# A change to a kernel

A Trainium2 kernel in raw Bass. Each change is traced through the code before it is run; then its result is given, and at the end why.

## The inputs

From the reference program:

~~~python
kernel_name = 'mk_metaformer_d2_conv_nchw96_r2_c54151'
~~~

The reference program's inputs, by name, type and shape:

~~~text
x: float32 [16, 48, 64, 64]
L0_conv_dw_w: float32 [4, 48, 1, 3, 3]
L0_conv_dw_b: float32 [4, 48]
L0_conv_pw_w: float32 [4, 48, 48, 1, 1]
L0_conv_pw_b: float32 [4, 48]
L0_conv_router_w: float32 [4, 48]
L0_conv_router_b: float32 [4]
L0_ffn_W1: float32 [192, 48]
L0_ffn_b1: float32 [192]
L0_ffn_W2: float32 [48, 192]
L0_ffn_b2: float32 [48]
L1_conv_ln_w: float32 [48]
L1_conv_ln_b: float32 [48]
L1_conv_in_w: float32 [4, 192, 48]
L1_conv_conv_w: float32 [4, 96, 4]
L1_conv_conv_b: float32 [4, 96]
L1_conv_xp_w: float32 [4, 38, 96]
L1_conv_dt_w: float32 [4, 96, 6]
L1_conv_dt_b: float32 [4, 96]
L1_conv_A_log: float32 [4, 96, 16]
L1_conv_Dp: float32 [4, 96]
L1_conv_out_w: float32 [4, 48, 96]
L1_ffn_W1: float32 [192, 48]
L1_ffn_b1: float32 [192]
L1_ffn_W2: float32 [48, 192]
L1_ffn_b2: float32 [48]
~~~

## The kernel

This version passes the check below. Parts that the changes do not touch are left out, as marked.

~~~python
from contextlib import ExitStack
import numpy as np
import concourse.bass as bass
from concourse import mybir
F32 = mybir.dt.float32
F16 = mybir.dt.float16
BF16 = mybir.dt.bfloat16
F8 = mybir.dt.float8e5
ALU = mybir.AluOpType
ACT = mybir.ActivationFunctionType
AXX = mybir.AxisListType.X
B, C, H, W = 16, 48, 64, 64
R = 2 * C
PX = H * W
PAIRS = B // 2
CH = 512
NCH = PX // CH
ROWS = CH // W
E = 4
TAPS = 9
HP = H + 2
HID = 4 * C
GRP = 32
GB = 4
NG = GRP // GB
ST = GRP * 2
QH = H // 2
L = QH * QH
DI = 2 * C
NS = 16
KC = 4
PADL = KC - 1
DG = 128 // NS
G = DI // DG
BLK = 32
NB = DI // BLK
GPB = BLK // DG
QUADS = 4
UNITS = 2 * QUADS
DT_SLOT = 4
OUT_SLOT = 8
LAG = 3
ACT_TAPS, DVE_TAPS, PE_TAPS = (0, 1, 2), (3, 4, 5), (6, 7, 8)
LN_DEPTH = 4
WA = 4 * R
ARENA = 31760
WS = KC + 3
SM = TAPS + 2
def program(nc, a):
    ctx = ExitStack()
    def sb(name, shape, dt=F32):
        return ctx.enter_context(nc.sbuf_tensor(name, shape, dt))
    def sem(name):
        return ctx.enter_context(nc.semaphore(name))
    with ctx:
# ... lines 56 to 84 left out
        small = sb("small", [DI, 2, WS])
# ... lines 86 to 104 left out
        arena = sb("arena", [128, ARENA])
        top = [0]
        def cut(rows, n, dt=F32, at=None):
            if at is None:
                at = top[0]
                top[0] += n
            v = arena[0:rows, at:at + n]
            return v if dt == F32 else v.bitcast(dt)
# ... lines 113 to 141 left out
        xip = cut(DI, PADL + L + 1)
# ... lines 143 to 148 left out
        du = two_of(cut(DI, 2 * L))
        at_parts = top[0]
        parts = [cut(DI, L, BF16) for _ in range(3)]
        cv = cut(DI, L, at=at_parts + 2 * L)
# ... lines 153 to 160 left out
        ps = ctx.enter_context(nc.psum_tensor("ps", [128, 8, 512], F32))
        def two(b, rows=128):
            return ps[0:rows, b:b + 2, :].rearrange("p b n -> p (b n)")
        const_in = sem("const_in")
# ... lines 165 to 182 left out
        expert_ready = sem("expert_ready")
        conv_ready = sem("conv_ready")
        gelu_ready = sem("gelu_ready")
        pw_ready = sem("pw_ready")
        mixed = sem("mixed")
        fc1_ready = sem("fc1_ready")
        hf_ready = sem("hf_ready")
        hr_ready = sem("hr_ready")
        h8_ready = sem("h8_ready")
        fc2_ready = sem("fc2_ready")
        yf_ready = sem("yf_ready")
        ffn_done = sem("ffn_done")
        centre_ready = sem("centre_ready")
        half_products = sem("half_products")
        pix_ps = sem("pix_ps")
        pix_act = sem("pix_act")
        pix_dve = sem("pix_dve")
        ln_act = sem("ln_act")
        ln_dve = sem("ln_dve")
        cen_ps = sem("cen_ps")
        wa_in = sem("wa_in")
        wo_in = sem("wo_in")
        w_cur = sem("w_cur")
        pads = sem("pads")
        inproj = sem("inproj")
        xip_ready = sem("xip_ready")
        sz_ready = sem("sz_ready")
        conv1 = sem("conv1")
        xi_ready = sem("xi_ready")
        dt_ready = sem("dt_ready")
        bc_evac = sem("bc_evac")
        bc_out = sem("bc_out")
        b_in = sem("b_in")
        c_in = sem("c_in")
        soft_act = sem("soft_act")
        soft_dve = sem("soft_dve")
        split_act = sem("split_act")
        split_dve = sem("split_dve")
        split_pool = sem("split_pool")
        sp_in = [sem("sp_in0"), sem("sp_in1")]
        taps_step = sem("taps_step")
        prods_ready = sem("prods_ready")
        first_taps = sem("first_taps")
        conv_done = sem("conv_done")
        mo_copied = sem("mo_copied")
        mo_added = sem("mo_added")
        skip_ready = sem("skip_ready")
        dbc_ready = sem("dbc_ready")
        ubc_ready = sem("ubc_ready")
        da_ready = sem("da_ready")
        bu_ready = sem("bu_ready")
        h_ready = sem("h_ready")
        pr_ready = sem("pr_ready")
        y_acc = sem("y_acc")
        yd_ready = sem("yd_ready")
# ... lines 238 to 249 left out
        CONST_IN = 16 * len(loads)
        ONE = 1
        T_IN, C_COL, T_ROW, C_ROW, T_NORM, T_OUT, C_INVH, T_BACK, C_INVW = range(9)
        NCR = GRP * R // 512
        SIZE = {s: NG for s in range(9)}
        SIZE[C_ROW] = NCR
        BY_ACT = [T_IN, C_COL, T_ROW, C_ROW, T_NORM, C_INVH, T_BACK]
        PS_PAIR = sum(SIZE.values())
        ACT_PAIR = sum(SIZE[s] for s in BY_ACT)
        def ps_before(s):
            return sum(SIZE[t] for t in range(s))
        def act_before(s):
            return sum(SIZE[t] for t in BY_ACT if t < s)
        IN_ORDER = (NG // 2,) + tuple(c for c in range(NG) if c != NG // 2)
        centre_ps = ps[:, NG // 2, GB * R:(GB + 1) * R]
        (D_SUMS, D_MASKED, _, D_CENTRED2, _, D_VAR2, D_NORMED2, _) = range(1, 9)
        A_SQUARE = 1
        (A_LOG_V, A_LOG_S, A_RSTD, A_ROOT, A_SQUARE2, _, A_LOG2, A_RSTD2) = range(NG + 1, NG + 9)
        LN_DVE, LN_ACT = 8, NG + 8
        CHAIN = 39
        SPL = 16 * 3 * NB
        def flat(t):
            return t.rearrange("p g r -> p (g r)")
        def image(t):
            return t.rearrange("p (h w) -> p h w", w=W)
        def tap_source(t, k):
            dy, dx = divmod(k, 3)
            return padded[:, t * ROWS + dy:t * ROWS + dy + ROWS, dx:dx + W]
        def scan_units(eng, piece, early, unit):
            early(0, 0)
            for slot in range(G):
                piece(slot, 0, 0)
            early(0, 1)
            unit(0, 0, None, (0, 1), (1, 0))
            with eng.Fori(0, QUADS - 2) as q:
                unit(q, 1, (q, 0), (q + 1, 0), (q + 1, 1))
                unit(q + 1, 0, (q, 1), (q + 1, 1), (q + 2, 0))
            q = QUADS - 2
            unit(q, 1, (q, 0), (q + 1, 0), (q + 1, 1))
            unit(q + 1, 0, (q, 1), (q + 1, 1), None)
            unit(q + 1, 1, (q + 1, 0), None, None)
        def settled(eng):
            eng.nop(nofuse=True)
        block = ctx.enter_context(nc.Block())
        @block.sync
        def _(sync):
            for counter in (ffn_done, mo_ready, mo_copied, mo_added):
                sync.sem_inc(counter, ONE)
            sync.sem_inc(conv1, KC * ONE)
            sync.sem_inc(out_stored, 16 * ONE)
            for dst, name in loads:
                sync.dma_start(dst, a[name]).then_inc(const_in, 16)
            sync.dma_start(xin[:], a["x"][0]).then_inc(x_in, 16)
            sync.dma_start(wa[:], a["wa"][0]).then_inc(wa_in, 16)
            def pair(p, last):
                with sync.Fori(0, QUADS) as q:
                    for i in range(2):
                        v = p * UNITS + q * 2 + i
                        sync.wait_ge(bc_evac, v + 1)
                        sync.dma_start(a["bc"][i], bc_rows).then_inc(bc_out, 16)
                        if i == 1:
                            sync.dma_start(wa[:], a["wa"][q + 1]).then_inc(wa_in, 16)
                        for k in range(3):
                            if k < 2:
                                sync.wait_ge(split_act, v * 4 + 2 * k + 2)
                            else:
                                sync.wait_ge(split_pool, v * 2 + 2)
                            for b in range(NB):
                                sync.dma_start(
                                    sp[k * BLK:(k + 1) * BLK, i, b].rearrange("p t n -> p (t n)"),
                                    parts[k][b * BLK:(b + 1) * BLK, :]).then_inc(sp_in[i], 16)
                            if k == 0:
                                sync.wait_ge(bc_out, (v + 1) * 16)
                                for mat, row, arrived in ((bmat, 0, b_in), (cmat, NS, c_in)):
                                    sync.dma_start(mat[:, i, :], a["bc"][i][row:row + NS, :]
                                                   .rearrange("(o s) n -> o s n", o=1)
                                                   .broadcast_to([DG, NS, L])).then_inc(arrived, 16)
                        if i == 1:
                            sync.wait_ge(mo_ready, v - 1 + ONE)
                            sync.dma_start(wo[:], a["wo"][q]).then_inc(wo_in, 16)
                if not last:
                    sync.wait_ge(pix_ps, p * PS_PAIR + ps_before(C_INVW))
                    sync.dma_start(xin[:], a["x"][p + 1]).then_inc(x_in, 16)
                for j in range(NCH):
                    sync.wait_ge(ffn_done, p * 2 * NCH + NCH + j + 1 + ONE)
                    sync.dma_start(a["out"][p][:, j * CH:(j + 1) * CH],
                                   x[:, j * CH:(j + 1) * CH]).then_inc(out_stored, 16)
            with sync.Fori(0, PAIRS - 1) as p:
                pair(p, False)
            pair(PAIRS - 1, True)
            sync.wait_ge(out_stored, 16 * NCH * PAIRS + 16 * ONE)
            sync.wait_ge(wa_in, 16 * (PAIRS * QUADS + 1))
        @block.tensor
        def _(pe):
# ... lines 344 to 347 left out
            pe.wait_ge(setup_dve, 1)
            def norm_mean(n, j, src, depth, first):
                if not (first and j < depth):
                    pe.wait_ge(normed, n - depth + 1)
                pe.matmul(ps[0:R, j % depth, :], centre[:], src[:, j * CH:(j + 1) * CH],
                          start=True, stop=True).then_inc(centred, 1)
            def norm_var(n, j, depth, first):
                pe.wait_ge(squared, n + 1)
                if not (first and j < depth):
                    pe.wait_ge(logged, n - depth + 1)
                pe.matmul(ps[0:R, depth + j % depth, :], average[:], sq[:, j % depth, :],
                          start=True, stop=True).then_inc(averaged, 1)
# ... lines 360 to 388 left out
            def turn(src, rows_in, rows_out, ready):
                for c in range(NG):
                    ready(c)
                    for g in range(GB):
                        mm = pe.transpose(ps[0:rows_out, c, g * rows_in:(g + 1) * rows_in],
                                          src(c * GB + g), ident[0:rows_in, 0:rows_in])
                    mm.then_inc(pix_ps, 1)
            def transform(src, mat, ready):
                for c in range(NG):
                    ready(c)
                    for g in range(GB):
                        mm = pe.matmul(ps[0:R, c, g * 128:(g + 1) * 128], src(c * GB + g), mat[:],
                                       start=True, stop=True)
                    mm.then_inc(pix_ps, 1)
            with pe.Fori(0, PAIRS) as p:
                pe.wait_ge(ffn_done, p * 2 * NCH + ONE)
                pe.wait_ge(x_in, (p + 1) * 16)
                n0 = p * 3 * NCH
# ... lines 407 to 434 left out
                for n, c in enumerate(IN_ORDER):
                    pe.wait_ge(ffn_done, p * 2 * NCH + c + 1 + ONE)
                    for g in range(GB):
                        px = (c * GB + g) * 128
# ... lines 439 to 445 left out
                def by_half(step):
                    def ready(c):
                        if c % (NG // 2) == 0:
                            pe.wait_ge(ln_dve, p * LN_DVE + step + c // (NG // 2))
                    return ready
                def all_by_act(stage):
                    def ready(c):
                        if c == 0:
                            pe.wait_ge(pix_act, p * ACT_PAIR + act_before(stage))
                    return ready
# ... lines 456 to 465 left out
                def input_product(q, i, k):
                    for c in range(2):
                        mm = pe.matmul(ps[0:DI, 6 + c, :], wa[:, (2 * k + i) * R:(2 * k + i + 1) * R],
                                       xq[:, bass.ds(q * L + c * 512, 512)], start=True, stop=True)
                    mm.then_inc(inproj, 1)
                def early(q, i):
                    if i == 0:
                        pe.wait_ge(wa_in, (p * QUADS + q + 1) * 16)
                    input_product(q, i, 0)
                def piece(slot, q, i):
                    v = p * UNITS + q * 2 + i
                    if slot == 0:
                        pe.wait_ge(xip_ready, v + 1)
                        input_product(q, i, 1)
                    if slot == DT_SLOT:
                        pe.wait_ge(w_cur, (v + 1) * 3)
                        pe.wait_ge(sz_ready, v + 1)
                        pe.wait_ge(xi_ready, v + 1)
                        for c in range(2):
                            mm = pe.matmul(ps[:, 6 + c, :], wdt[:, i, :], xi[:, i, c * 512:(c + 1) * 512],
                                           start=True, stop=True)
                        mm.then_inc(dt_ready, 1)
                def states(v, m):
                    pe.wait_ge(pr_ready, v * G + m + 1)
                    for c in range(2):
                        mm = pe.matmul(ps[0:DI, c, :], gather[:, m, :], pr[:, m % LAG, c * 512:(c + 1) * 512],
                                       start=(m == 0), stop=(m == G - 1))
                    mm.then_inc(y_acc, 1)
                def project(v, q, i):
                    pe.wait_ge(wo_in, (p * QUADS + q + 1) * 16)
                    pe.wait_ge(yz_ready, v + 1)
                    for c in range(2):
                        mm = pe.matmul(ps[0:R, 6 + c, :], wo[:, i, :], yz[:, c * 512:(c + 1) * 512],
                                       start=True, stop=True)
                    mm.then_inc(mo_ready, 1)
                def unit(q, i, before, after, then):
# ... lines 502 to 504 left out
                    for m in range(G):
# ... lines 506 to 530 left out
                        if m == OUT_SLOT and before:
                            if after:
                                pe.wait_ge(bc_evac, v + 2)
                            else:
                                pe.wait_ge(mo_added, p * QUADS + q + ONE)
                            project(v - 1, *before)
                        if m == G - 1 and then:
                            if not before:
                                pe.wait_ge(bc_evac, v + 2)
                            elif i == 1:
                                pe.wait_ge(mo_copied, p * QUADS + q + 1 + ONE)
                            else:
                                pe.wait_ge(mo_added, p * QUADS + q + ONE)
                            early(*then)
                def early_or_first(q, i):
                    if i == 1:
                        pe.wait_ge(bc_evac, p * UNITS + 1)
                    early(q, i)
                scan_units(pe, piece, early_or_first, unit)
                v = (p + 1) * UNITS - 1
                for m in range(G - LAG, G):
                    states(v, m)
                pe.wait_ge(mo_copied, (p + 1) * QUADS + ONE)
                project(v, QUADS - 1, 1)
                pe.wait_ge(mo_added, (p + 1) * QUADS + ONE)
                turn(lambda g: col[:, g * 128:(g + 1) * 128], R, 128, lambda c: None)
                transform(lambda g: xd[:, g, :], dct_i,
# ... lines 558 to 564 left out
        def _(act):
# ... lines 566 to 569 left out
            act.wait_ge(setup_dve, 1)
            def square(n, j, depth, first):
                act.wait_ge(centred, n + 1)
                if not (first and j < depth):
                    act.wait_ge(averaged, n - depth + 1)
                act.activation(sq[:, j % depth, :], ps[0:R, j % depth, :], ACT.Square).then_inc(squared, 1)
            def inv_std(n, j, e, depth, first):
                act.wait_ge(averaged, n + 1)
                if not (first and j < depth):
                    act.wait_ge(rstd_ready, n - depth + 1)
                act.activation(lnv[:, j % depth, :], ps[0:R, depth + j % depth, :], ACT.Ln,
                               bias=eps[0:R, e:e + 1]).then_inc(logged, 1)
                act.wait_ge(logged, n + 1)
                if not (first and j < depth):
                    act.wait_ge(normed, n - depth + 1)
                act.activation(rstd[:, j % depth, :], lnv[:, j % depth, :], ACT.Exp,
                               scale=-0.5).then_inc(rstd_ready, 1)
            def ffn(p, layer):
                n0 = p * 3 * NCH + (1 + layer) * NCH
                f0 = p * 2 * NCH + layer * NCH
                for t in range(NCH + 2):
# ... lines 591 to 594 left out
                    if 0 <= t - 2 < NCH:
# ... lines 596 to 599 left out
                        act.activation(hf[:, j % 2, :], ps[:, 4:7, :].rearrange("p b n -> p (b n)"),
                                       ACT.Copy).then_inc(hf_ready, 1)
            def evac(p, stage, dst, rows, cols):
                for c in range(SIZE[stage]):
                    act.wait_ge(pix_ps, p * PS_PAIR + ps_before(stage) + c + 1)
                    act.activation(dst[:, c * cols:(c + 1) * cols], ps[0:rows, c, 0:cols],
                                   ACT.Copy).then_inc(pix_act, 1)
            def evac_turned(p, stage, dst):
                turned = dst[:].rearrange("p (v u) -> p u v", u=W)
                for c in range(NG):
                    act.wait_ge(pix_ps, p * PS_PAIR + ps_before(stage) + c + 1)
                    act.activation(turned[:, 2 * GB * c:2 * GB * (c + 1), :],
                                   ps[0:R, c, :].rearrange("p (u v) -> p u v", v=W),
                                   ACT.Copy).then_inc(pix_act, 1)
            with act.Fori(0, PAIRS) as p:
                act.wait_ge(ffn_done, p * 2 * NCH + ONE)
                settled(act)
                exp_table()
# ... lines 618 to 623 left out
                act.wait_ge(logit_max, p + 1)
                act.activation(rt[:, 1, :], rt[:, 0, :], ACT.Exp, bias=rs[:, 0:1]).then_inc(exps_ready, 1)
                act.preload_act_table(ACT.Gelu)
                act.wait_ge(expert_ready, p + 1)
                for t in range(NCH + 3):
                    if t < NCH:
                        if t >= 4:
                            act.wait_ge(first_taps, (p * NCH + t - 3) * 2)
                        for k in ACT_TAPS:
                            act.activation(image(prods[:, t % 4, k, :]), tap_source(t, k), ACT.Copy,
                                           scale=sel_small[:, k:k + 1]).then_inc(prods_ready, 1)
                    if t >= 3:
                        j = t - 3
# ... lines 637 to 639 left out
                        act.activation(gel[:, j % 2, :], taps[:, j % 4, :], ACT.Gelu,
                                       bias=sel_small[:, TAPS:TAPS + 1]).then_inc(gelu_ready, 1)
                exp_table()
                ffn(p, 0)
                chunk = lambda t, c: flat(t)[:, c * GB * R:(c + 1) * GB * R]
                for n, c in enumerate(IN_ORDER):
                    act.wait_ge(pix_ps, p * PS_PAIR + ps_before(T_IN) + n + 1)
                    act.activation(chunk(pix, c), ps[:, c, 0:GB * R], ACT.Copy).then_inc(pix_act, 1)
                    act.activation(chunk(pix2, c), ps[:, c, 0:GB * R], ACT.Square).then_inc(ln_act, 1)
                l0 = p * LN_ACT
                d0 = p * LN_DVE
                halves = lambda t: [flat(t)[:, h * GRP * R // 2:(h + 1) * GRP * R // 2] for h in range(2)]
                act.wait_ge(ln_dve, d0 + D_SUMS)
                act.activation(nrm[:, 1, :], nrm[:, 0, :], ACT.Ln, bias=eps[:, 0:1],
                               scale=1.0 / C).then_inc(ln_act, 1)
                act.activation(nrm[:, 3, :], nrm[:, 0, :], ACT.Ln).then_inc(ln_act, 1)
                act.wait_ge(ln_act, l0 + A_LOG_V)
                act.activation(nrm[:, 2, :], nrm[:, 1, :], ACT.Exp, scale=-0.5).then_inc(ln_act, 1)
                act.wait_ge(ln_act, l0 + A_LOG_S)
                act.activation(nrm[:, 4, :], nrm[:, 3, :], ACT.Exp, scale=0.5).then_inc(ln_act, 1)
                evac_turned(p, C_COL, col)
                evac(p, T_ROW, flat(pix2), 128, GB * R)
                evac(p, C_ROW, flat(xd[:]), 128, 512)
                for h in range(2):
                    act.wait_ge(ln_dve, d0 + D_CENTRED2 + h)
                    act.activation(halves(pix2)[h], halves(pix)[h], ACT.Square).then_inc(ln_act, 1)
                act.wait_ge(ln_dve, d0 + D_VAR2)
                act.activation(st[:, 2, :], st[:, 1, :], ACT.Ln, bias=eps[:, 1:2],
                               scale=1.0 / C).then_inc(ln_act, 1)
                act.wait_ge(ln_act, l0 + A_LOG2)
                act.activation(st[:, 3, :], st[:, 2, :], ACT.Exp, scale=-0.5).then_inc(ln_act, 1)
                xq4 = xq[:].rearrange("p (a b h w) -> p b w a h", a=2, b=2, h=QH)
                for c in range(NG):
                    act.wait_ge(pix_ps, p * PS_PAIR + ps_before(T_NORM) + c + 1)
                    w0 = 2 * GB * c
                    act.activation(xq4[:, w0 // QH, w0 % QH:w0 % QH + 2 * GB],
                                   ps[0:R, c, :].rearrange("p (w a h) -> p w a h", a=2, h=QH),
                                   ACT.Identity, bias=ln_wb[:, 1:2], scale=ln_wb[:, 0:1]).then_inc(pix_act, 1)
                def early(q, i):
                    v = p * UNITS + q * 2 + i
                    act.wait_ge(inproj, v * 2 + 1)
                    act.wait_ge(conv1, v * KC + KC * ONE)
                    act.activation(xip[:, PADL:PADL + L], two(6, DI), ACT.Copy).then_inc(xip_ready, 1)
                def piece(slot, q, i, first=True):
                    v = p * UNITS + q * 2 + i
                    if slot == DT_SLOT - 1:
                        act.preload_act_table(ACT.Silu)
                        act.wait_ge(conv1, (v + 1) * KC + KC * ONE)
                        if not first:
                            act.wait_ge(yd_ready, v - 1)
                        act.activation(xi[:, i, :], cv, ACT.Silu,
                                       bias=small[:, i, KC:KC + 1]).then_inc(xi_ready, 1)
                        act.wait_ge(inproj, v * 2 + 2)
                        if not first:
                            act.wait_ge(yz_ready, v - 1)
                        act.activation(sz[:, i, :], two(6, DI), ACT.Silu).then_inc(sz_ready, 1)
                        exp_table()
                    if slot == DT_SLOT:
                        act.wait_ge(dt_ready, v + 1)
                        act.activation(sp_abs, two(6, DI), ACT.Abs,
                                       bias=small[:, i, KC + 1:KC + 2]).then_inc(soft_act, 1)
                    if slot == DT_SLOT + 1:
                        act.wait_ge(soft_act, v * 3 + 1)
                        act.activation(sp_log, sp_abs, ACT.Exp, scale=-1.0).then_inc(soft_act, 1)
                        act.wait_ge(soft_act, v * 3 + 2)
                        act.activation(sp_abs, sp_log, ACT.Ln, bias=eps[0:DI, 2:3]).then_inc(soft_act, 1)
                        act.wait_ge(soft_dve, v * 3 + 1)
                        act.activation(bc_rows, two(6)[DI:128, :], ACT.Copy).then_inc(bc_evac, 1)
                    part = lambda k, t: parts[k][:, t * L:(t + 1) * L]
                    if slot == DT_SLOT + 2:
                        act.wait_ge(soft_dve, v * 3 + 2)
                        act.activation(part(0, 0), du[:, 0, :], ACT.Copy).then_inc(split_act, 1)
                    if slot == DT_SLOT + 3:
                        act.wait_ge(soft_dve, v * 3 + 3)
                        act.activation(part(0, 1), du[:, 1, :], ACT.Copy).then_inc(split_act, 1)
                    if slot in (DT_SLOT + 3, DT_SLOT + 4):
                        t = slot - DT_SLOT - 3
                        act.wait_ge(split_dve, v * 2 + t + 1)
                        act.activation(part(1, t), du[:, t, :], ACT.Copy).then_inc(split_act, 1)
                def unit(q, i, before, after, then):
                    v = p * UNITS + q * 2 + i
                    for m in range(G):
                        act.wait_ge(dbc_ready, v * G + m + 1)
                        if before or m >= 2:
                            act.wait_ge(h_ready, v * G + m - 1)
                        act.activation(da[:, m % 2, :], two(2), ACT.Exp,
                                       scale=a_cur[:, i, m:m + 1]).then_inc(da_ready, 1)
                        if after:
                            piece(m, *after, not before)
                        if m == OUT_SLOT + 1 and i == 1:
                            act.wait_ge(mo_ready, v + ONE)
                            colq = col[:].rearrange("p (b w a h) -> p a b h w", a=2, b=2, w=QH)
                            act.activation(colq[:, q // 2, q % 2], two(6, R).rearrange("p (h w) -> p h w", w=QH),
                                           ACT.Copy).then_inc(mo_copied, 1)
                        if m == G - 1 and then:
                            early(*then)
                scan_units(act, piece, early, unit)
                evac_turned(p, C_INVH, xq)
                evac(p, T_BACK, flat(pix), 128, GB * R)
                ffn(p, 1)
        @block.vector
        def _(dve):
            dve.wait_ge(const_in, CONST_IN)
            for f, r in ((w1f, w1[:]), (w2f, w2[:]), (b1f, b1q[:]), (b2f, b2q[:])):
                last = dve.tensor_copy(r, f, saturate=False)
            last.then_inc(dve_chain, 1)
            dve.wait_ge(dve_chain, 1)
            dve.tensor_copy(spread[:], spread_in)
            dve.tensor_copy(b1[:], b1q[:])
            dve.tensor_copy(b2[:], b2q[:])
            dve.wait_ge(setup_act, 1)
            dve.tensor_scalar(a_all[:], a_exp, -1.0, None, ALU.mult)
            dve.wait_ge(setup_pe, 1)
            dve.tensor_copy(wdt_all[:, :, 0:DI], ps[0:DI, 0:QUADS, 0:DI]).then_inc(setup_dve, 1)
            dve.wait_ge(setup_dve, 1)
            def ffn(p, layer):
                n0 = p * 3 * NCH + (1 + layer) * NCH
                f0 = p * 2 * NCH + layer * NCH
                for t in range(1, NCH + 4):
                    if 0 <= t - 4:
                        j = t - 4
                        dve.wait_ge(fc2_ready, f0 + j + 1)
                        if j >= 2:
                            dve.wait_ge(yb_ready, f0 + j - 1)
# ... lines 764 to 772 left out
                    if 0 <= t - 2 < NCH:
# ... lines 774 to 777 left out
                        dve.tensor_scalar(hr[:, j % 2, 0:2 * CH], hf[:, j % 2, 0:2 * CH],
                                          b1[:, layer, 0:1], 0.0, ALU.add, ALU.max).then_inc(hr_ready, 1)
                        dve.tensor_scalar(hr[:, j % 2, 2 * CH:], hf[:, j % 2, 2 * CH:],
                                          b1[:, layer, 1:2], 0.0, ALU.add, ALU.max).then_inc(hr_ready, 1)
                    if 0 <= t - 4:
                        j = t - 4
                        dve.wait_ge(yf_ready, f0 + j + 1)
                        if j >= 2:
                            dve.wait_ge(ffn_done, f0 + j - 1 + ONE)
                        dve.tensor_scalar(yb[:, j % 2, :], yf[:, j % 2, :], b2[:, layer:layer + 1], None,
                                          ALU.add).then_inc(yb_ready, 1)
                    if 0 <= t - 2 < NCH:
                        j = t - 2
# ... lines 791 to 795 left out
            with dve.Fori(0, PAIRS) as p:
                steps = [0]
                def link(ins):
                    steps[0] += 1
                    ins.then_inc(dve_chain, 1)
                    dve.wait_ge(dve_chain, p * CHAIN + 1 + steps[0])
                dve.wait_ge(borders, (p + 1) * 2)
# ... lines 803 to 818 left out
                link(dve.reduce_max(rs[:, 1:2], rt[:, 0, :], AXX))
                dve.tensor_scalar(rs[:, 0:1], rs[:, 1:2], -1.0, None, ALU.mult).then_inc(logit_max, 1)
                dve.wait_ge(exps_ready, p + 1)
                link(dve.reduce_sum(rs[:, 2:3], rt[:, 1, :], AXX))
# ... lines 823 to 843 left out
                dve.wait_ge(expert_ready, p + 1)
                dve.wait_ge(out_stored, p * 16 * NCH + 16 * ONE)
                for t in range(NCH + 2):
                    if t < NCH:
                        acc = taps[:, t % 4, :]
                        dve.wait_ge(first_taps, (p * NCH + t + 1) * 2)
                        for n, k in enumerate(DVE_TAPS):
                            if n:
                                dve.wait_ge(taps_step, (p * NCH + t) * len(DVE_TAPS) + n)
                            dve.scalar_tensor_tensor(out=image(acc), in0=tap_source(t, k),
                                                     scalar=sel_small[:, k:k + 1], in1=image(acc),
                                                     op0=ALU.mult, op1=ALU.add).then_inc(taps_step, 1)
                        dve.wait_ge(taps_step, (p * NCH + t + 1) * len(DVE_TAPS))
                        dve.wait_ge(conv_ready, p * NCH + t + 1)
                        dve.tensor_tensor(acc, acc, ps[0:R, t % 4, :], ALU.add).then_inc(conv_done, 1)
                    if t >= 2:
                        j = t - 2
                        dve.wait_ge(pw_ready, p * NCH + j + 1)
                        dve.scalar_tensor_tensor(out=x[:, j * CH:(j + 1) * CH], in0=ps[0:R, 4 + j % 4, :],
                                                 scalar=pw_bias[:, 0:1], in1=xin[:, j * CH:(j + 1) * CH],
                                                 op0=ALU.add, op1=ALU.add).then_inc(mixed, 1)
                ffn(p, 0)
                a0 = p * LN_ACT
# ... lines 867 to 872 left out
                def subtract_mean(src, h):
                    link(dve.reduce_sum(half_st(0, h), rows(half(src, h)), AXX))
                    link(dve.tensor_scalar(half_st(1, h), half_st(0, h), 1.0 / C, None, ALU.mult))
                    dve.tensor_tensor(rows(half(pix, h)), rows(half(src, h)), spread_c(half_st(1, h)),
                                      ALU.subtract).then_inc(ln_dve, 1)
                def scale(k, h):
                    dve.tensor_tensor(rows(half(pix, h)), rows(half(pix, h)), spread_c(half_st(k, h)),
                                      ALU.mult).then_inc(ln_dve, 1)
# ... lines 881 to 900 left out
                link(dve.tensor_tensor(by_image(st[:, 5, :]), by_image(nrm[:, 5, 0:ST]),
                                       of_centre(nrm[:, 5, ST:ST + 2]), ALU.mult))
                link(dve.tensor_scalar(st[:, 6, :], st[:, 5, :], 1e-6, None, ALU.add))
                link(dve.reciprocal(st[:, 5, :], st[:, 6, :]))
                link(dve.tensor_tensor(st[:, 0, :], st[:, 4, :], nrm[:, 2, 0:ST], ALU.mult))
                link(dve.tensor_tensor(by_image(st[:, 1, :]), by_image(st[:, 0, :]),
                                       of_centre(nrm[:, 2, ST:ST + 2]), ALU.mult))
                link(dve.tensor_tensor(st[:, 6, :], st[:, 1, :], st[:, 5, :], ALU.mult))
                link(dve.scalar_tensor_tensor(out=st[:, 7, :], in0=st[:, 6, :], scalar=0.7,
                                              in1=nrm[:, 2, 0:ST], op0=ALU.is_ge, op1=ALU.mult))
                for h in range(2):
                    scale(7, h)
                for h in range(2):
                    dve.wait_ge(pix_act, p * ACT_PAIR + act_before(C_ROW) + (h + 1) * NCR // 2)
                    subtract_mean(xd, h)
                for h in range(2):
                    dve.wait_ge(ln_act, a0 + A_SQUARE2 + h)
                    ins = dve.reduce_sum(half_st(1, h), rows(half(pix2, h)), AXX)
                ins.then_inc(ln_dve, 1)
                dve.wait_ge(ln_act, a0 + A_RSTD2)
                for h in range(2):
                    scale(3, h)
                assert steps[0] == CHAIN, steps
                dve.wait_ge(pads, p + 1)
                colq = col[:].rearrange("p (b w a h) -> p a b h w", a=2, b=2, w=QH)
                def early(q, i):
                    dve.tensor_copy(small[:, i, :], small_all[:, q, :]).then_inc(w_cur, 1)
                    dve.tensor_copy(wdt[:, i, :], wdt_all[:, q, :]).then_inc(w_cur, 1)
                def piece(slot, q, i, first=True):
                    v = p * UNITS + q * 2 + i
                    if slot == 0:
                        dve.tensor_copy(a_cur[:, i, :], a_all[:, q, :]).then_inc(w_cur, 1)
                    for k in {0: (0, 1), 1: (2,), 2: (3,)}.get(slot, ()):
                        if k == 0:
                            dve.wait_ge(w_cur, v * 3 + 2)
                            dve.wait_ge(xip_ready, v + 1)
                            if not first:
                                dve.wait_ge(xi_ready, v)
                            ins = dve.tensor_scalar(cv, xip[:, 0:L], small[:, i, 0:1], None, ALU.mult)
                        else:
                            dve.wait_ge(conv1, v * KC + k + KC * ONE)
                            ins = dve.scalar_tensor_tensor(
                                out=cv, in0=xip[:, k:k + L], scalar=small[:, i, k:k + 1], in1=cv,
                                op0=ALU.mult, op1=ALU.add)
                        ins.then_inc(conv1, 1)
                    if slot == DT_SLOT:
                        dve.wait_ge(dt_ready, v + 1)
                        dve.wait_ge(soft_act, v * 3 + 1)
                        if not first:
                            dve.wait_ge(split_pool, v * 2)
                        dve.tensor_scalar(du[:, 0, :], two(6, DI), small[:, i, KC + 1:KC + 2], 0.0,
                                          ALU.add, ALU.max).then_inc(soft_dve, 1)
                    if slot == DT_SLOT + 1:
                        dve.wait_ge(soft_dve, v * 3 + 1)
                        dve.wait_ge(soft_act, v * 3 + 3)
                        dve.tensor_tensor(du[:, 0, :], du[:, 0, :], sp_abs, ALU.add).then_inc(soft_dve, 1)
                    if slot == DT_SLOT + 2:
                        dve.wait_ge(soft_dve, v * 3 + 2)
                        dve.tensor_tensor(du[:, 1, :], du[:, 0, :], xi[:, i, :], ALU.mult).then_inc(soft_dve, 1)
                    if slot in (DT_SLOT + 2, DT_SLOT + 3):
                        t = slot - DT_SLOT - 2
                        dve.wait_ge(soft_dve, v * 3 + 3)
                        dve.wait_ge(split_act, v * 4 + t + 1)
                        dve.tensor_tensor(du[:, t, :], du[:, t, :], parts[0][:, t * L:(t + 1) * L],
                                          ALU.subtract).then_inc(split_dve, 1)
                def add_skip(v, i):
                    dve.wait_ge(y_acc, (v + 1) * G)
                    dve.wait_ge(skip_ready, v + 1)
                    dve.scalar_tensor_tensor(out=yz, in0=xi[:, i, :], scalar=skip_w[:, 0:1],
                                             in1=two(0, DI), op0=ALU.mult, op1=ALU.add).then_inc(yd_ready, 1)
                def gate(v, i):
                    dve.wait_ge(yd_ready, v + 1)
                    dve.tensor_tensor(yz, yz, sz[:, i, :], ALU.mult).then_inc(yz_ready, 1)
                def add_output(v, q):
                    dve.wait_ge(mo_ready, v + 1 + ONE)
                    dve.wait_ge(mo_copied, p * QUADS + q + 1 + ONE)
                    dst = colq[:, q // 2, q % 2]
                    dve.tensor_tensor(dst, dst, two(6, R).rearrange("p (h w) -> p h w", w=QH),
                                      ALU.add).then_inc(mo_added, 1)
                def unit(q, i, before, after, then):
                    v = p * UNITS + q * 2 + i
                    for m in range(G):
                        if m == LAG + 1:
                            if before:
                                dve.wait_ge(yd_ready, v)
                            dve.tensor_copy(skip_w[:], small_all[:, q, KC + 2:KC + 3]).then_inc(skip_ready, 1)
                        if m == LAG - 1 and before:
                            add_skip(v - 1, 1 - i)
                        if m == LAG and before:
# ... lines 990 to 993 left out
                        if m == 0:
                            dve.wait_ge(b_in, (v + 1) * 16)
                        dve.tensor_tensor(bu[:, m % 2, :], two(4), bmat[:, i, :], ALU.mult).then_inc(bu_ready, 1)
                        dve.wait_ge(da_ready, v * G + m + 1)
                        dve.wait_ge(bu_ready, v * G + m + 1)
                        if before or m >= 2:
                            dve.wait_ge(pr_ready, v * G + m - 1)
                        dve.tensor_tensor_scan(hs[:, m % 2, :], da[:, m % 2, :], bu[:, m % 2, :], 0.0,
                                               ALU.mult, ALU.add).then_inc(h_ready, 1)
                        if after:
                            piece(m, *after, not before)
# ... lines 1005 to 1013 left out
                for c in range(NG):
                    dve.wait_ge(pix_ps, p * PS_PAIR + ps_before(T_OUT) + c + 1)
                    part = flat(xd[:])[:, c * GB * R:(c + 1) * GB * R]
                    dve.tensor_tensor(part, part, ps[:, c, 0:GB * R], ALU.add).then_inc(pix_dve, 1)
                for c in range(NG):
                    dve.wait_ge(pix_ps, p * PS_PAIR + ps_before(C_INVW) + c + 1)
                    part = x[:, c * 512:(c + 1) * 512]
                    dve.tensor_tensor(part, part, ps[0:R, c, :], ALU.add).then_inc(pix_dve, 1)
                ffn(p, 1)
        @block.gpsimd
        def _(pool):
            pool.wait_ge(setup_dve, 1)
            def ffn(p, layer):
                f0 = p * 2 * NCH + layer * NCH
                for j in range(NCH):
                    pool.wait_ge(yb_ready, f0 + j + 1)
                    xj = x[:, j * CH:(j + 1) * CH]
                    pool.tensor_tensor(xj, xj, yb[:, j % 2, :], ALU.add).then_inc(ffn_done, 1)
            with pool.Fori(0, PAIRS) as p:
                pool.wait_ge(ffn_done, p * 2 * NCH + ONE)
                settled(pool)
                pool.memset(padded[:, 0:HP:HP - 1, :], 0.0).then_inc(borders, 1)
                pool.memset(padded[:, 1:1 + H, 0:HP:HP - 1], 0.0).then_inc(borders, 1)
                for t in range(NCH):
                    acc = taps[:, t % 4, :]
                    pool.wait_ge(prods_ready, (p * NCH + t) * 3 + 2)
                    if t >= 4:
                        pool.wait_ge(gelu_ready, p * NCH + t - 3)
                    pool.tensor_tensor(acc, prods[:, t % 4, 0, :], prods[:, t % 4, 1, :],
                                       ALU.add).then_inc(first_taps, 1)
                    pool.wait_ge(prods_ready, (p * NCH + t) * 3 + 3)
                    pool.wait_ge(first_taps, (p * NCH + t) * 2 + 1)
                    pool.tensor_tensor(acc, acc, prods[:, t % 4, 2, :], ALU.add).then_inc(first_taps, 1)
                ffn(p, 0)
                pool.wait_ge(centre_ready, p + 1)
                for n, c in enumerate(IN_ORDER):
                    if c >= NG // 2:
                        groups = slice(c * GB, (c + 1) * GB)
                        pool.wait_ge(pix_act, p * ACT_PAIR + act_before(T_IN) + n + 1)
                        pool.tensor_tensor(xd[:, groups, :], pix[:, groups, :],
                                           cb[:].rearrange("p (o r) -> p o r", o=1)
                                           .broadcast_to([128, GB, R]), ALU.mult).then_inc(half_products, 1)
                pool.memset(xip[:, 0:PADL], 0.0).then_inc(pads, 1)
                def piece(slot, q, i):
                    v = p * UNITS + q * 2 + i
                    if slot in (DT_SLOT + 3, DT_SLOT + 4):
                        t = slot - DT_SLOT - 3
                        pool.wait_ge(split_act, v * 4 + 3 + t)
                        half = slice(t * L, (t + 1) * L)
                        pool.tensor_tensor(parts[2][:, half], du[:, t, :], parts[1][:, half],
                                           ALU.subtract).then_inc(split_pool, 1)
                def unit(q, i, before, after, then):
                    v = p * UNITS + q * 2 + i
                    pool.wait_ge(c_in, (v + 1) * 16)
                    for m in range(G):
                        if after:
                            piece(m, *after)
                        pool.wait_ge(h_ready, v * G + m + 1)
                        if before or m >= LAG:
                            pool.wait_ge(y_acc, v * G + m - LAG + 1)
                        pool.tensor_tensor(pr[:, m % LAG, :], hs[:, m % 2, :], cmat[:, i, :],
                                           ALU.mult).then_inc(pr_ready, 1)
                scan_units(pool, piece, lambda q, i: None, unit)
                ffn(p, 1)
def dct_matrix(n):
    k = np.arange(n)
    m = np.cos(np.pi * (2 * k[None, :] + 1) * k[:, None] / (2 * n)) * np.sqrt(2.0 / n)
    m[0] *= 1.0 / np.sqrt(2.0)
    return m.astype(np.float32)
def constants():
# ... lines 1084 to 1097 left out
    return {
# ... lines 1099 to 1106 left out
        "rank": np.tile(np.arange(E, 0, -1, dtype=np.float32), (R, 1)),
        "eps": np.tile(np.array([1e-6, 1e-5, 1.0], np.float32), (128, 1)),
    }
def layouts(v):
    f = {k: np.asarray(t) for k, t in v.items()}
    def twice(t):
        return np.concatenate([t, t], axis=0)
    def diagonal(t):
        o = np.zeros((2, t.shape[0], 2, t.shape[1]), np.float32)
        o[0, :, 0] = t
        o[1, :, 1] = t
        return o.reshape(2 * t.shape[0], 2 * t.shape[1])
# ... lines 1119 to 1125 left out
    o["router_b"] = np.tile(f["L0_conv_router_b"], (R, 1))
# ... lines 1127 to 1163 left out
def kernel(**inputs):
    import concourse.bacc as bacc
    from concourse.bass_utils import run_bass_kernel_spmd
    arrays = {k: np.ascontiguousarray(t) for k, t in {**constants(), **layouts(inputs)}.items()}
    nc = bacc.Bacc("TRN2", target_bir_lowering=False, num_devices=1)
    args = {k: nc.dram_tensor(f"in_{k}", t.shape, mybir.dt.from_np(t.dtype), kind="ExternalInput").ap()
            for k, t in arrays.items()}
    args["bc"] = nc.dram_tensor("bc", (2, 2 * NS, PX // QUADS), F32, kind="Internal").ap()
    args["out"] = nc.dram_tensor("out", (PAIRS, R, PX), F32, kind="ExternalOutput").ap()
    program(nc, args)
    r = run_bass_kernel_spmd(nc, [{f"in_{k}": t for k, t in arrays.items()}], core_ids=[0])
    return np.asarray(r.results[0]["out"]).reshape(B, C, H, W)
~~~

## The check

Each version is built for the chip and then run in the instruction-level simulator with its race detector on. The run must end, and the outputs must be finite and agree with the reference within bounds. A version can fail by a data race, a semaphore race, a deadlock, NaN or inf, wrong values, a read of memory that it has not written, or a refusal by the build. The simulator fills memory that was never written with NaN and refuses most reads of bytes that still belong to an earlier tile.

## Change 1, to the kernel above

~~~diff
--- before.py
+++ after.py
@@ -207,6 +207,7 @@
         inproj = sem("inproj")
         xip_ready = sem("xip_ready")
         sz_ready = sem("sz_ready")
+        tap0_ready = sem("tap0_ready")
         conv1 = sem("conv1")
         xi_ready = sem("xi_ready")
         dt_ready = sem("dt_ready")
@@ -295,7 +296,7 @@
         def _(sync):
             for counter in (ffn_done, mo_ready, mo_copied, mo_added):
                 sync.sem_inc(counter, ONE)
-            sync.sem_inc(conv1, KC * ONE)
+            sync.sem_inc(conv1, (KC - 1) * ONE)
             sync.sem_inc(out_stored, 16 * ONE)
             for dst, name in loads:
                 sync.dma_start(dst, a[name]).then_inc(const_in, 16)
@@ -678,13 +679,19 @@
                 def early(q, i):
                     v = p * UNITS + q * 2 + i
                     act.wait_ge(inproj, v * 2 + 1)
-                    act.wait_ge(conv1, v * KC + KC * ONE)
+                    act.wait_ge(conv1, (v + ONE) * (KC - 1))
                     act.activation(xip[:, PADL:PADL + L], two(6, DI), ACT.Copy).then_inc(xip_ready, 1)
                 def piece(slot, q, i, first=True):
                     v = p * UNITS + q * 2 + i
+                    if slot == 0:
+                        act.wait_ge(xip_ready, v + 1)
+                        act.wait_ge(w_cur, v * 3 + 2)
+                        if not first:
+                            act.wait_ge(xi_ready, v)
+                        act.activation(cv, xip[:, 0:L], ACT.Copy, scale=small[:, i, 0:1]).then_inc(tap0_ready, 1)
                     if slot == DT_SLOT - 1:
                         act.preload_act_table(ACT.Silu)
-                        act.wait_ge(conv1, (v + 1) * KC + KC * ONE)
+                        act.wait_ge(conv1, (v + 1 + ONE) * (KC - 1))
                         if not first:
                             act.wait_ge(yd_ready, v - 1)
                         act.activation(xi[:, i, :], cv, ACT.Silu,
@@ -698,19 +705,22 @@
                         act.wait_ge(dt_ready, v + 1)
                         act.activation(sp_abs, two(6, DI), ACT.Abs,
                                        bias=small[:, i, KC + 1:KC + 2]).then_inc(soft_act, 1)
+                        if not first:
+                            act.wait_ge(split_pool, v * 2)
+                        act.activation(du[:, 0, :], two(6, DI), ACT.Relu,
+                                       bias=small[:, i, KC + 1:KC + 2]).then_inc(soft_act, 1)
                     if slot == DT_SLOT + 1:
-                        act.wait_ge(soft_act, v * 3 + 1)
+                        act.wait_ge(soft_act, v * 4 + 1)
                         act.activation(sp_log, sp_abs, ACT.Exp, scale=-1.0).then_inc(soft_act, 1)
-                        act.wait_ge(soft_act, v * 3 + 2)
+                        act.wait_ge(soft_act, v * 4 + 3)
                         act.activation(sp_abs, sp_log, ACT.Ln, bias=eps[0:DI, 2:3]).then_inc(soft_act, 1)
-                        act.wait_ge(soft_dve, v * 3 + 1)
                         act.activation(bc_rows, two(6)[DI:128, :], ACT.Copy).then_inc(bc_evac, 1)
                     part = lambda k, t: parts[k][:, t * L:(t + 1) * L]
                     if slot == DT_SLOT + 2:
-                        act.wait_ge(soft_dve, v * 3 + 2)
+                        act.wait_ge(soft_dve, v * 2 + 1)
                         act.activation(part(0, 0), du[:, 0, :], ACT.Copy).then_inc(split_act, 1)
                     if slot == DT_SLOT + 3:
-                        act.wait_ge(soft_dve, v * 3 + 3)
+                        act.wait_ge(soft_dve, v * 2 + 2)
                         act.activation(part(0, 1), du[:, 1, :], ACT.Copy).then_inc(split_act, 1)
                     if slot in (DT_SLOT + 3, DT_SLOT + 4):
                         t = slot - DT_SLOT - 3
@@ -733,6 +743,7 @@
                                            ACT.Copy).then_inc(mo_copied, 1)
                         if m == G - 1 and then:
                             early(*then)
+                act.wait_ge(pads, p + 1)
                 scan_units(act, piece, early, unit)
                 evac_turned(p, C_INVH, xq)
                 evac(p, T_BACK, flat(pix), 128, GB * R)
@@ -930,36 +941,23 @@
                     v = p * UNITS + q * 2 + i
                     if slot == 0:
                         dve.tensor_copy(a_cur[:, i, :], a_all[:, q, :]).then_inc(w_cur, 1)
-                    for k in {0: (0, 1), 1: (2,), 2: (3,)}.get(slot, ()):
-                        if k == 0:
-                            dve.wait_ge(w_cur, v * 3 + 2)
-                            dve.wait_ge(xip_ready, v + 1)
-                            if not first:
-                                dve.wait_ge(xi_ready, v)
-                            ins = dve.tensor_scalar(cv, xip[:, 0:L], small[:, i, 0:1], None, ALU.mult)
+                    if slot in range(KC - 1):
+                        k = slot + 1
+                        if k == 1:
+                            dve.wait_ge(tap0_ready, v + 1)
                         else:
-                            dve.wait_ge(conv1, v * KC + k + KC * ONE)
-                            ins = dve.scalar_tensor_tensor(
-                                out=cv, in0=xip[:, k:k + L], scalar=small[:, i, k:k + 1], in1=cv,
-                                op0=ALU.mult, op1=ALU.add)
-                        ins.then_inc(conv1, 1)
-                    if slot == DT_SLOT:
-                        dve.wait_ge(dt_ready, v + 1)
-                        dve.wait_ge(soft_act, v * 3 + 1)
-                        if not first:
-                            dve.wait_ge(split_pool, v * 2)
-                        dve.tensor_scalar(du[:, 0, :], two(6, DI), small[:, i, KC + 1:KC + 2], 0.0,
-                                          ALU.add, ALU.max).then_inc(soft_dve, 1)
+                            dve.wait_ge(conv1, (v + ONE) * (KC - 1) + k - 1)
+                        dve.scalar_tensor_tensor(out=cv, in0=xip[:, k:k + L], scalar=small[:, i, k:k + 1],
+                                                 in1=cv, op0=ALU.mult, op1=ALU.add).then_inc(conv1, 1)
                     if slot == DT_SLOT + 1:
-                        dve.wait_ge(soft_dve, v * 3 + 1)
-                        dve.wait_ge(soft_act, v * 3 + 3)
+                        dve.wait_ge(soft_act, v * 4 + 4)
                         dve.tensor_tensor(du[:, 0, :], du[:, 0, :], sp_abs, ALU.add).then_inc(soft_dve, 1)
                     if slot == DT_SLOT + 2:
-                        dve.wait_ge(soft_dve, v * 3 + 2)
+                        dve.wait_ge(soft_dve, v * 2 + 1)
                         dve.tensor_tensor(du[:, 1, :], du[:, 0, :], xi[:, i, :], ALU.mult).then_inc(soft_dve, 1)
                     if slot in (DT_SLOT + 2, DT_SLOT + 3):
                         t = slot - DT_SLOT - 2
-                        dve.wait_ge(soft_dve, v * 3 + 3)
+                        dve.wait_ge(soft_dve, v * 2 + 2)
                         dve.wait_ge(split_act, v * 4 + t + 1)
                         dve.tensor_tensor(du[:, t, :], du[:, t, :], parts[0][:, t * L:(t + 1) * L],
                                           ALU.subtract).then_inc(split_dve, 1)
~~~

### Trace

1. The hunks, in order.
   - Semaphores: adds `tap0_ready`.
   - sync: `conv1` is pre-raised by (KC-1)*ONE = 3 instead of 4.
   - ACT `early`: the `conv1` threshold becomes `(v + ONE) * (KC - 1)`, ahead of the `xip` write.
   - ACT `piece` slot 0: a new Copy with scale writes `cv` from `xip[:, 0:L]` and `small`. At slot 3 the `conv1` threshold changes.
   - ACT slot 4: a new Relu from banks 6 and 7 writes `du[:, 0, :]`. `soft_act` goes to four per v.
   - ACT slots 5 to 7: thresholds change, and the `soft_dve` wait before `bc_rows` goes.
   - ACT: waits on `pads` before `scan_units`.
   - DVE `piece`: loses tap 0 and the add/max into `du`. Taps 1 to 3 stay at slots 0 to 2, and `soft_dve` goes to two per v.

2. `conv1` counts. At v=0, `early` waits for 3, which only sync supplies, because DVE's tap 1 waits `tap0_ready`, which follows that wait on ACT. Taps raise it to 4, 5, 6. Tap 2 (k=2) waits 3+1=4 and tap 3 waits 5. Slot 3 waits (0+1+1)*3=6. `early` for v=1 waits 6, so `xip` is rewritten after tap 3 of v=0. Middle, v=9: start 30, tap waits 31 and 32, Silu 33. Last, v=63: start 192, Silu 195. Each value is reached by exactly one increment, and the sync increment is ordered before DVE's first through ACT. The counts close.

3. Who writes what tap 0 reads? `xip[:, 3:]` comes from ACT's own `early`, covered by `act.wait_ge(xip_ready, v + 1)`. `xip[:, 0:3]` comes from Pool's memset, and ACT now waits `pads` at p+1. `small[:, i, 0]` comes from DVE's `early`, whose two increments bring `w_cur` to v*3+2; the third comes at slot 0. At v=0 that is 2, and at v=1 it is 5. DVE's `early` for v runs before ACT's slot 0 for it needs it; part of DVE's `unit` is left out, but PE's unchanged `w_cur` wait at (v+1)*3 confirms three per v. All three sources are ordered.

4. Can the `pads` wait hang? Pool's memset follows `half_products`, which needs `pix_act` from T_IN. ACT issues those evacuations long before its new wait. No cycle.

5. Does ACT overwrite `cv` too early? `cv` sits at `at_parts + 2 * L`, the words of `parts[2]`. So tap 0 of v+1, in unit v, must follow the sync DMAs that read `parts[2]` for v. ACT waits `dbc_ready` at v*G+m+1 before calling `piece`. The matmul behind it contracts over `sp`, whose partitions hold all three parts. PE's wait line is left out, but the full `SPL` count of `16 * 3 * NB` is defined for it, and the hunk does not touch it. ACT therefore inherits that order from PE.

6. The old `cv` reader is ACT's Silu. When not first, `act.wait_ge(xi_ready, v)` covers it. For v=1 the flag is first, because `before` is None in unit 0. Then Silu(0) raised `xi_ready`, PE waited on it before the dt matmul, and that led to `dt_ready`, the splits, `sp_in` and `dbc_ready`, which ACT has waited on. For v=8 (p=1) the same chain ran in the previous pair. Closed without the skipped wait.

7. `cv` and `du` live in the arena, so other phases may hold the same words, and ACT is now the writer. Before the scan ACT has taken every T_NORM result through `pix_ps`. Those PE transposes follow DVE's `scale(3, h)`, and with it DVE's earlier work in the pair; the `pads` wait covers Pool up to that point. The exact overlay is left out, but all three engines' earlier work is behind ACT there.

8. Relu into `du[:, 0, :]`. Its source is banks 6 and 7 after `dt_ready`; Copy, Relu and Abs need no special table, since the Trainium skill's ScalarE page says cheap functions such as relu and copy are in every set. The bias is the same [96,1] operand as Abs uses, and the output is fp32 SBUF. The previous readers of `du` for v-1 end with Pool's subtract, covered by `split_pool` v*2. For v=1 that wait is skipped, but sync waits `split_pool` v*2+2 at v=0 before the third DMA set, hence `sp_in`, hence `dbc_ready`. Ordered.

9. `soft_act` at v=0: Abs 1, Relu 2, Exp 3, Ln 4. Exp waits 1, Ln waits 3, and DVE's add waits 4, so Relu and Ln are both complete before `du` is read and written. At v=9 the values are 37 to 40 and the waits 37, 39, 40. The last, v=63, reaches 256. The increments all come from ACT, whose queue the Trainium skill's PSUM page calls strict FIFO, and the Ln wait at 3 also covers Relu.

10. `soft_dve` at v=0: add 1, product 2. ACT's `part(0, 0)` waits 1 and `part(0, 1)` waits 2. DVE's product waits 1 and the subtracts wait 2 plus `split_act` v*4+t+1. At v=9 the values are 19 and 20. `xi` reaches the product through PE's `xi_ready` wait, `dt_ready`, and `soft_act`. Consistent.

11. Does the removed `soft_dve` wait before `bc_rows` open a hole? It put DVE's PSUM read of banks 6 and 7 ahead of the evacuation, so that `bc_evac` covered that read for PE. That read is now ACT's own Relu, complete before Ln by the wait at v*4+3. `bc_evac` therefore still tells PE that the banks are free. For the DMA reading the old `bc_rows`: sync waits `bc_out` before sending `b_in`. In unit v-1, DVE waits `b_in` at m=0, and ACT at m=5 waits `h_ready`. That orders the overwrite. No collision with `add_output` either, since PE waits `mo_added` or `mo_copied` before it reuses the banks.

12. Waits that left DVE: `xip_ready`, `w_cur` and `xi_ready` are carried by `tap0_ready`, whose producer waited on them. `dt_ready` and `split_pool` moved with Relu. `small` for v+2 is rewritten by DVE after it waited `tap0_ready` and `soft_act` v*4+4, so ACT's two new reads are finished.

13. Progress in unit 0: ACT issues da for m=0 and then tap 0 for v=1, whose `early(0, 1)` ran before the unit. DVE scans m=0, then does tap 1. At m=2 DVE does tap 3, needing from ACT nothing later than da for m=2. ACT at m=3 issues da first and then waits `conv1` 9, supplied by taps up to m=2. In the prologue, slots 0 to 2 run alike. No mutual wait appears.

14. Values: tap 0 is the same product with the same per-partition scale, and Relu of x plus bias equals add then max with zero. The fp32 results stay equivalent.

15. Weighing: no fault found. The riskiest new access is ACT's write of `cv` over `parts[2]`, closed by `act.wait_ge(dbc_ready, v * G + m + 1)`; what remains is the left-out overlay and PE lines. The forecast is that the version passes.

Verdict before the run: it passes the check (chance of passing: 88 in 100).

### Result

The version passed the check.

## Why change 1 passed

A near version failed with a data race:

~~~text
RaceCondition: Single-core race (core 0)
READ(arena) without proper synchronization with prior op WRITE(arena) which is Pool instruction #36, but this READ is only synchronized with Pool instructions through #35.
Prior Instruction I-5817 :  PL Memset out=[dt.float32@arena_set:[[31760, 96], [1, 3]]] mode=Const constant=0  update:S[pads]++1
Current Instruction I-2769 : ACT Activation wait:S[xip_ready]>=R[Activation_tmp_2375] out=[dt.float32@arena_set+20484:[[31760, 96], [1, 1024]]] in=[dt.float32@arena_set:[[31760, 96], [1, 1024]], 0, dt.float32@small_set:[[14, 96], [1, 1]], 0] func=ActivationFunctionType.Copy  update:S[tap0_ready]++1
~~~

From that version to this one:

~~~diff
--- before.py
+++ after.py
@@ -686,4 +686,5 @@
                     if slot == 0:
                         act.wait_ge(xip_ready, v + 1)
+                        act.wait_ge(w_cur, v * 3 + 2)
                         if not first:
                             act.wait_ge(xi_ready, v)
@@ -743,4 +744,5 @@
                         if m == G - 1 and then:
                             early(*then)
+                act.wait_ge(pads, p + 1)
                 scan_units(act, piece, early, unit)
                 evac_turned(p, C_INVH, xq)
~~~

The change moves tap 0 from DVE to ACT, so ACT becomes a reader of all of `xip[:, 0:L]`. Its first three columns are not ACT's own work: Pool fills them with `pool.memset(xip[:, 0:PADL], 0.0).then_inc(pads, 1)`. `act.wait_ge(xip_ready, v + 1)` covers only ACT's own evacuation into `xip[:, PADL:PADL + L]`.

In the passing kernel DVE read those columns after `dve.wait_ge(pads, p + 1)`, and took `small` from its own copy through `w_cur`. Here `act.wait_ge(pads, p + 1)` orders the memset, and `act.wait_ge(w_cur, v * 3 + 2)` orders `small`.

The near version had neither line. Its message names exactly that pair: I-2769, an ACT Copy reading from the start of the arena, against I-5817, Pool's memset of 3 columns there, seen by ACT only through Pool instruction #35. The deciding rule, that a cross-engine read needs a wait chain to its writer, comes from the message and agrees with the Trainium skill's page on independent engines.

DVE raises `w_cur` only after its own `pads` wait, so the `w_cur` line likely orders the memset too. Either line alone was not run.

On a chip. No chip run of this version is shown, and a pass in the simulator leaves that open.

The trace in hindsight. The forecast was right. Step 3 decided it: it named three sources of tap 0's operands and the line for each, including Pool's memset and `pads`; step 4 showed that the new wait cannot hang. Recounted: `conv1` 33 for v=9 and 195 for v=63, `soft_act` 37 to 40 and 256, `soft_dve` 19 and 20. Steps 5 and 7 rested on the left-out PE wait and the unseen arena overlay. The passing run settles them for the simulator only.

To carry over. When an operation moves to another engine, list every writer of each byte it reads, border columns and weights included, and check that the new engine has its own wait chain to each; the old engine's waits do not move along by themselves.
